# A change to a kernel

A Trainium2 kernel in raw Bass. Each change is traced through the code before it is run; then its result is given, and at the end why.

## The inputs

The reference program's inputs, by name, type and shape:

~~~text
L0_attn_x: float32 [8, 512, 128]
L0_attn_Wg: float32 [128, 128]
L0_attn_bg: float32 [128]
L0_attn_Wi: float32 [128, 128]
L0_attn_bi: float32 [128]
L0_attn_A: float32 [128]
L0_attn_Bp: float32 [128]
L0_attn_Cp: float32 [128]
L0_attn_Dp: float32 [128]
L0_attn_gamma: float32 [128]
L0_attn_beta: float32 [128]
L0_attn_Wfg: float32 [128, 128]
L0_attn_bfg: float32 [128]
L0_attn_Wfu: float32 [128, 128]
L0_attn_bfu: float32 [128]
L0_attn_Wfd: float32 [128, 128]
L0_attn_bfd: float32 [128]
L0_attn_Wo: float32 [128, 128]
L0_attn_bo: float32 [128]
L0_ffn_Wg: float32 [128, 12]
L0_ffn_Wup: float32 [12, 128, 512]
L0_ffn_bup: float32 [12, 512]
L0_ffn_Wdown: float32 [12, 512, 128]
L0_ffn_bdown: float32 [12, 128]
~~~

## The kernel

This version passes the check below. Parts that the changes do not touch are left out, as marked.

~~~python
from contextlib import ExitStack
import concourse.bass as bass
from concourse import mybir
F32 = mybir.dt.float32
BF16 = mybir.dt.bfloat16
F32R = mybir.dt.float32r
U32 = mybir.dt.uint32
I32 = mybir.dt.int32
ALU = mybir.AluOpType
ACT = mybir.ActivationFunctionType
AX = mybir.AxisListType
P = 128
D = 128
HID = 512
E = 12
K = 3
T = 4096
NH = 2
NT = T // P // NH
NQ = NT // 4
NTL = (K * NT * P + E * (P - 1)) // P
NG = (NTL + 3) // 4
CAP = NT * P + P
NC = 3
NYG = 12
NB = 3
START = 7
STRIDE = 7
RSQRT_SEED = float(0x5F3759DF)
class Queues:
    def __init__(self, sems):
        self.sem = sems
        self.q = {e: [] for e in sems}
        self.n = {e: 0 for e in sems}
        self.landed = {}
    def op(self, e, fn, *waits):
        self.n[e] += 1
        self.q[e].append((waits, fn, self.sem[e], 1))
        return self.sem[e], self.n[e]
    def dma(self, e, fn, sem, *waits):
        self.landed[sem.name] = self.landed.get(sem.name, 0) + 16
        self.q[e].append((waits, fn, sem, 16))
        return sem, self.landed[sem.name]
    def do(self, e, fn, *waits):
        self.q[e].append((waits, fn, None, 0))
    def wait(self, e, *waits):
        self.q[e].append((waits, None, None, 0))
    def emit(self, e, eng):
        seen = {}
        for waits, fn, sem, by in self.q[e]:
            for s, v in waits:
                if seen.get(s.name, 0) < v:
                    eng.wait_ge(s, v)
                    seen[s.name] = v
            if fn is not None:
                i = fn(eng)
                if sem is not None:
                    i.then_inc(sem, by)
def macaron_kernel(nc, a, out):
    with ExitStack() as ctx:
        def sb(name, shape, dt=F32):
            return ctx.enter_context(nc.sbuf_tensor(name, shape, dt))
        def sem(name):
            return ctx.enter_context(nc.semaphore(name))
        psum = [ctx.enter_context(nc.psum_tensor(f"ps{i}", [P, 512], F32)) for i in range(8)]
        xs = [nc.dram_tensor(f"xs{h}", [E * CAP, D], F32, kind="Internal").ap() for h in range(NH)]
        ys = [nc.dram_tensor(f"ys{h}", [NTL * P, D], F32, kind="Internal").ap() for h in range(NH)]
        WH, WL = sb("WH", [P, E, HID], F32R), sb("WL", [P, E, HID], F32R)
        WD = sb("WD", [P, E, HID])
        B3, D3 = sb("B3", [3, E, HID], BF16), sb("D3", [3, E, D], BF16)
        one3 = sb("one3", [3, P], BF16)
        X = sb("X", [P, NH * NT, D])
        XN = [sb(f"XN{h}", [P, NT, D]) for h in range(NH)]
# ... lines 74 to 80 left out
        ident = sb("ident", [P, P])
        LT = sb("LT", [P, P], BF16)
# ... lines 83 to 91 left out
        chains = []
# ... lines 93 to 103 left out
        V = [sb(f"V{h}", [P, NT, 8]) for h in range(NH)]
        dV, eV = sb("dV", [P, NT, K]), sb("eV", [P, NT, K])
        sV, rV = sb("sV", [P, NT]), sb("rV", [P, NT])
        WK = [sb(f"WK{h}", [P, NT, K]) for h in range(NH)]
        OH = [sb(f"OH{h}", [P, K, NT, E], BF16) for h in range(NH)]
        SX = [sb(f"SX{h}", [P, K, NT], U32) for h in range(NH)]
        SXF = [sb(f"SXF{h}", [P, K, NT]) for h in range(NH)]
        SY = [sb(f"SY{h}", [P, K, NT], U32) for h in range(NH)]
        RC = [sb(f"RC{h}", [P, 2, E]) for h in range(NH)]
# ... lines 113 to 117 left out
        eW = [sb(f"eW{h}", [1, NTL], U32) for h in range(NH)]
        eD = [sb(f"eD{h}", [1, NTL], U32) for h in range(NH)]
        eR = [sb(f"eR{h}", [1, NTL], U32) for h in range(NH)]
        eP = [sb(f"eP{h}", [1, E], U32) for h in range(NH)]
        xl = [sb(f"xl{i}", [P, 4, D]) for i in range(2)]
        xTh = [sb(f"xTh{i}", [P, 512], F32R) for i in range(2)]
        xTl = [sb(f"xTl{i}", [P, 512], F32R) for i in range(2)]
        G = [sb(f"G{i}", [P, 512]) for i in range(NB)]
        hT = [sb(f"hT{i}", [P, 512]) for i in range(NB)]
        Ys = [sb(f"Ys{i}", [P, 4, D]) for i in range(2)]
        YG = sb("YG", [P, NYG, D])
        s_eng = {e: sem("s_" + e) for e in ("pe", "dve", "act", "pool")}
        Q = Queues({**s_eng, "sp": s_eng["pe"]})
        op, dma = Q.op, Q.dma
# ... lines 132 to 135 left out
        s_xl = [sem(f"s_xl{i}") for i in range(2)]
        s_ys = [sem(f"s_ys{i}") for i in range(2)]
# ... lines 138 to 154 left out
        def load_up(x):
            t_up[x] = dma("sp", lambda e: e.dma_start(stage[x % 6][:], a["ffn_Wup"][x]), s_up[x % 6],
                          *stage_free.get(x - 6, []))
# ... lines 158 to 179 left out
        t_lt = op("pool", lambda e: e.memset(ones[:], 1.0))
# ... lines 181 to 186 left out
        def split_weights():
            for x in range(E):
                t = op("act", lambda e, x=x: e.activation(WH[:, x, :], stage[x % 6][:], ACT.Copy), t_up[x])
                t = op("dve", lambda e, x=x: e.tensor_tensor(WL[:, x, :], stage[x % 6][:], WH[:, x, :].bitcast(F32),
                                                             ALU.subtract), t, t_up[x])
                stage_free[x] = [t]
                if x + 6 < E:
                    load_up(x + 6)
            t_split = t
            for n in range(3):
                t = op("dve", lambda e, n=n: e.tensor_copy(bp[n], br[n]), t_br, t)
                if n < 2:
                    t2 = op("dve", lambda e, n=n: e.tensor_tensor(br[n + 1], br[n], bp[n], ALU.subtract), t)
                dma("sp", lambda e, n=n: e.dma_start(B3[n:n + 1, :, :], bp[n][:, 0:HID]), s_b3, t)
                t_b3 = dma("sp", lambda e, n=n: e.dma_start(D3[n:n + 1, :, :], bp[n][:, HID:HID + D]), s_b3, t)
                t = t2
            return t_split, t_b3
        def attn_consts():
            op("dve", lambda e: e.tensor_scalar(bgh[:], vec["bg"][:], 0.5, None, ALU.mult), t_v)
            op("dve", lambda e: e.tensor_scalar(bfgh[:], vec["bfg"][:], 0.5, None, ALU.mult))
            op("dve", lambda e: e.tensor_scalar(cD[:], vec["Dp"][:], 0.5, None, ALU.mult))
            t = op("dve", lambda e: e.tensor_tensor(bc[:], vec["Bp"][:], vec["Cp"][:], ALU.mult))
            op("dve", lambda e: e.tensor_scalar(cB[:], bc[:], 0.5, None, ALU.mult), t)
            t = op("dve", lambda e: e.memset(Arep[:], 0.0))
            return op("dve", lambda e: e.tensor_scalar(Arep[:], Arep[:], vec["A"][:, 0:1], None, ALU.add), t)
# ... lines 212 to 214 left out
        def bank():
            b = turn[0] % len(side_banks)
            turn[0] += 1
            return b, side_banks[b], bank_free[b]
        tokX = {g: [t_x[g]] for g in range(NH * NQ)}
        tokSX, tokSY = [[], []], [[], []]
        tokRC, t_tab, t_scat, t_load = [[], []], [None, None], [[], []], [[], []]
        t_ys, t_gat = [[], []], [[], []]
        t_pad = [None, None]
        def norm_rows(c, src, dst, eps, ready, dst_free=()):
            def stats(e):
                for j in range(4):
                    i = e.bn_stats(c.st6[:, j, :], src[j])
                return i
            def aggr(e):
                for j in range(4):
                    i = e.bn_aggr(c.mv[:, j, :], c.st6[:, j, :])
                return i
            t = op("dve", stats, *ready)
            t = op("dve", aggr, t)
            t = op("dve", lambda e: e.tensor_scalar(c.v1[:], c.mv[:, :, 1], eps, None, ALU.add), t)
            t = op("dve", lambda e: e.tensor_scalar(c.na[:].bitcast(U32), c.v1[:].bitcast(U32), 1, None,
                                                    ALU.logical_shift_right), t)
            t = op("dve", lambda e: e.tensor_scalar(c.nr[:].bitcast(I32), c.na[:].bitcast(I32), -1.0, RSQRT_SEED,
                                                    ALU.mult, ALU.add), t)
            for _ in range(3):
                t = op("dve", lambda e: e.tensor_tensor(c.na[:], c.nr[:], c.nr[:], ALU.mult), t)
                t = op("dve", lambda e: e.scalar_tensor_tensor(c.nb[:], c.na[:], -0.5, c.v1[:], ALU.mult, ALU.mult), t)
                t = op("dve", lambda e: e.scalar_tensor_tensor(c.nr[:], c.nb[:], 1.5, c.nr[:], ALU.add, ALU.mult), t)
            def scale(e):
                for j in range(4):
                    i = e.tensor_scalar(dst[j], src[j], c.mv[:, j, 0:1], c.nr[:, j:j + 1], ALU.subtract, ALU.mult)
                return i
            return op("dve", scale, t, *dst_free)
        def turn4(src, ready):
            b, ps, free = bank()
            def go(e):
                for j in range(4):
                    i = e.transpose(ps[:, j * P:(j + 1) * P], src[j], ident[:])
                return i
            return b, ps, op("pe", go, t_id, *ready, *free)
        def side_mm(w, rhs, ready):
            b, ps, free = bank()
            return b, ps, op("pe", lambda e: e.matmul(ps[:], w[:], rhs[:], start=True, stop=True), *ready, *free)
        def route_quad(c, h, q):
            g = h * NQ + q
            dst = [XN[h][:, 4 * q + j, :] for j in range(4)]
            t_xn = norm_rows(c, [X[:, 4 * g + j, :] for j in range(4)], dst, 1e-5, tokX[g] + c.done, t_scat[h])
            yield
            yield
            b, ps, t = turn4(dst, [t_xn])
            tc = op("act", lambda e, ps=ps: e.activation(c.sT[:], ps[:], ACT.Copy), t)
            bank_free[b] = [tc]
            yield
            b, lg, free = bank()
            def logits(e):
                for j in range(4):
                    i = e.matmul(lg[:, j * E:(j + 1) * E], c.sT[:, j * P:(j + 1) * P], wgate[:], start=True, stop=True)
                return i
            t = op("pe", logits, tc, t_wg, *free)
            t = op("dve", lambda e: e.tensor_copy(c.L[:], lg[:, 0:4 * E].rearrange("p (t e) -> p t e", e=E)), t)
            bank_free[b] = [t]
            v = V[h][:, 4 * q:4 * q + 4, :]
            def maxes(e):
                for j in range(4):
                    i = e.max(v[:, j, :], c.L[:, j, :])
                return i
            def idxs(e):
                for j in range(4):
                    i = e.max_index(c.IX[:, j, :], v[:, j, :], c.L[:, j, :])
                return i
            t = op("dve", maxes, t, *tokSY[h])
            t = op("dve", idxs, t)
            t = op("dve", lambda e: e.tensor_copy(c.IF[:], c.IX[:, :, 0:K]), t)
            yield
            oh = [OH[h][:, k, 4 * q:4 * q + 4, :] for k in range(K)]
            def hot(e):
                for k in range(K):
                    i = e.tensor_tensor(oh[k], c.IF[:, :, k:k + 1].to_broadcast([P, 4, E]),
                                        io12[:, :].rearrange("p (o e) -> p o e", o=1).to_broadcast([P, 4, E]),
                                        ALU.is_equal)
                return i
            t = op("dve", hot, t, t_cst, *tokSY[h])
            t = op("dve", lambda e: e.tensor_tensor(c.M01[:], oh[0], oh[1], ALU.add), t)
            t = op("dve", lambda e: e.tensor_tensor(c.M[:], c.M01[:], oh[2], ALU.add), t)
            yield
            yield
            b, ct, free = bank()
            def count(e):
                m = c.M[:, :, :].rearrange("p t e -> p (t e)")
                e.matmul(ct[:, 0:4 * E], LT[:], m, start=True, stop=True)
                for j in range(3):
                    e.matmul(ct[:, (j + 1) * E:4 * E].rearrange("p (t e) -> p t e", e=E), ones[:],
                             c.M[:, j:j + 1, :].to_broadcast([P, 3 - j, E]),
                             start=False, stop=True, skip_group_check=True)
                for j in range(4):
                    i = e.matmul(ct[:, 4 * E:5 * E], ones[:], c.M[:, j, :], start=(j == 0), stop=(j == 3))
                return i
            tp = op("pe", count, t, t_lt, *free)
            yield
            before = cap[:] if q == 0 else RC[h][:, (q - 1) % 2, :]
            t = op("dve", lambda e: e.tensor_tensor(
                c.SL2[:], ct[:, 0:4 * E].rearrange("p (t e) -> p t e", e=E),
                before.rearrange("p (o e) -> p o e", o=1).to_broadcast([P, 4, E]), ALU.add), tp, *tokRC[h])
            tokRC[h] = [op("dve", lambda e: e.tensor_tensor(RC[h][:, q % 2, :], ct[:, 4 * E:5 * E], before, ALU.add),
                           *tokRC[h], *tokSY[h])]
            bank_free[b] = list(tokRC[h])
            t = op("dve", lambda e: e.tensor_tensor(
                c.tk[:, :, :, :].rearrange("p k t e -> p k (t e)"),
# ... lines 324 to 327 left out
            t = op("dve", lambda e: e.tensor_copy(SX[h][:, :, 4 * q:4 * q + 4], SXF[h][:, :, 4 * q:4 * q + 4]), t,
                   *t_scat[h])
            tokSX[h] = [t]
            c.done = [t]
            for j in range(4):
                for k in range(K):
                    x = dma("pool", lambda e, j=j, k=k: e.indirect_dma_start(
                        xs[h], bass.IndirectOffsetOnAxis(SX[h][:, k, 4 * q + j:4 * q + j + 1], 0),
                        XN[h][:, 4 * q + j, :], None, bounds_check=E * CAP - 1, oob_is_err=False),
                        s_sc[h], t, t_xn, *t_load[h])
            if q == NQ - 1:
                t_scat[h] = [x]
            yield
        def route_tail(h):
            last = RC[h][:, (NQ - 1) % 2, :]
            t = op("dve", lambda e: e.tensor_tensor(cnt[:], last, cap[:], ALU.subtract), *tokRC[h])
            op("dve", lambda e: e.tensor_copy(eP[h][:], last[0:1, :]))
            t = op("dve", lambda e: e.tensor_tensor(
                gt[:], cnt[:, :].rearrange("p (e o) -> p e o", o=1).to_broadcast([P, E, NT]),
                ioc[:, :].rearrange("p (o t) -> p o t", o=1).to_broadcast([P, E, NT]), ALU.is_gt), t)
            t = op("dve", lambda e: e.tensor_reduce(nte[:], gt[:], AX.X, ALU.add), t)
            t = op("dve", lambda e: e.tensor_tensor_scan(end[:], one12[:], nte[:], 0.0, ALU.mult, ALU.add), t)
            op("dve", lambda e: e.tensor_scalar(enl[:], end[:], -1.0, None, ALU.add), t)
            t = op("dve", lambda e: e.tensor_tensor(base[:], end[:], nte[:], ALU.subtract), t)
            td = op("dve", lambda e: e.scalar_tensor_tensor(dlt[:], base[:], float(P), cap[:], ALU.mult, ALU.subtract), t)
            t = op("dve", lambda e: e.tensor_scalar(ie[:], iotl[:], enl[0:1, E - 1:E], None, ALU.min), td)
            t = op("dve", lambda e: e.tensor_tensor(
                ge[:], ie[:, :].rearrange("p (i o) -> p i o", o=1).to_broadcast([1, NTL, E]),
                end[0:1, :].rearrange("p (o e) -> p o e", o=1).to_broadcast([1, NTL, E]), ALU.is_ge), t)
            t = op("dve", lambda e: e.tensor_reduce(EF[:], ge[:], AX.X, ALU.add), t)
            op("dve", lambda e: e.tensor_scalar(eW[h][:], EF[:], float(HID), None, ALU.mult), t)
            op("dve", lambda e: e.tensor_scalar(eD[h][:], EF[:], float(D), None, ALU.mult))
            t = op("dve", lambda e: e.tensor_tensor(
                oe[:], EF[:, :].rearrange("p (i o) -> p i o", o=1).to_broadcast([1, NTL, E]),
                io12[0:1, :].rearrange("p (o e) -> p o e", o=1).to_broadcast([1, NTL, E]), ALU.is_equal), t)
            t = op("dve", lambda e: e.tensor_tensor(
                ge[:], oe[:], dlt[0:1, :].rearrange("p (o e) -> p o e", o=1).to_broadcast([1, NTL, E]), ALU.mult), t)
            t = op("dve", lambda e: e.tensor_reduce(RF[:], ge[:], AX.X, ALU.add), t)
            t_tab[h] = op("dve", lambda e: e.scalar_tensor_tensor(eR[h][:], ie[:], float(P), RF[:], ALU.mult, ALU.subtract), t)
            yield
            t = op("dve", lambda e: e.tensor_tensor(
                tky[:, :, :, :].rearrange("p k t e -> p (k t) e"), OH[h][:, :, :, :].rearrange("p k t e -> p (k t) e"),
                dlt[:, :].rearrange("p (o e) -> p o e", o=1).to_broadcast([P, K * NT, E]), ALU.mult), td)
            t2 = op("dve", lambda e: e.tensor_tensor(
                dV[:], V[h][:, :, 0:K], V[h][:, :, 0:1].to_broadcast([P, NT, K]), ALU.subtract))
            t2 = op("act", lambda e: e.activation(eV[:], dV[:], ACT.Exp), t2)
            yield
            t2 = op("dve", lambda e: e.tensor_reduce(sV[:], eV[:], AX.X, ALU.add), t2)
            t2 = op("dve", lambda e: e.reciprocal(rV[:], sV[:]), t2)
            op("dve", lambda e: e.scalar_tensor_tensor(
                WK[h][:], eV[:], 0.5, rV[:, :].rearrange("p (t o) -> p t o", o=1).to_broadcast([P, NT, K]),
                ALU.mult, ALU.mult), t2)
            t = op("dve", lambda e: e.tensor_reduce(SYF[:], tky[:], AX.X, ALU.add), t)
            tokSY[h] = [op("dve", lambda e: e.tensor_tensor(SY[h][:], SYF[:], SXF[h][:], ALU.add), t, *t_gat[h])]
            def pads(e):
                _, v = nc.values_load_multi_w_load_instructions(
                    eP[h][0:1, :], engines=(e.engine,), min_val=0, max_val=E * CAP - P,
                    skip_runtime_bounds_check_because=COUNTS)
                regs[("pad", h)] = v
            Q.do("sp", pads, t_tab[h])
            for x in range(E):
                t_pad[h] = dma("sp", lambda e, x=x: e.dma_start(
                    xs[h][bass.ds(regs[("pad", h)][x], P), :], zero[:]), s_pad[h], t_zero, *t_load[h])
            yield
        COUNTS = "worked out on the chip from counts of at most a half's tokens"
        regs = {}
        xl_free, xT_free, H_free, Ys_free = ([[], []] for _ in range(4))
        G_free, hT_free = ([[] for _ in range(NB)] for _ in range(2))
        XT_free, HT_free, Y_free = [], [], []
        xT_ready = [None, None]
        t_G, t_hT = {}, {}
        def flat(x):
            return x[:, :, :].rearrange("p e n -> p (e n)")
        def ffn(h):
            HB, HTB, XTB, YB = psum[0:2], psum[2], psum[3], psum[4]
            UH, UL, DN, UB, DB = (flat(x) for x in (WH, WL, WD, B3, D3))
            ysv = ys[h].rearrange("(t p) d -> p t d", p=P)
            t_x_in = {}
            def size(g):
                return min(4, NTL - 4 * g)
            def registers(e, name, table, g, top):
                def go(eng):
                    _, v = nc.values_load_multi_w_load_instructions(
                        table[0:1, 4 * g:4 * g + size(g)], engines=(eng.engine,), min_val=0, max_val=top,
                        skip_runtime_bounds_check_because=COUNTS)
                    for j in range(size(g)):
                        regs[(name, 4 * g + j)] = v[j]
                Q.do(e, go, t_tab[h])
            def load(g):
                registers("sp", "row", eR[h], g, E * CAP - P)
                for j in range(size(g)):
                    t_x_in[g] = dma("sp", lambda e, j=j: e.dma_start(
                        xl[g % 2][:, j, :], xs[h][bass.ds(regs[("row", 4 * g + j)], P), :]),
                        s_xl[g % 2], *t_scat[h], t_pad[h], *xl_free[g % 2])
            def turn_x(g):
                n = size(g)
                def go(e):
                    for j in range(n):
                        i = e.transpose(XTB[:, j * P:(j + 1) * P], xl[g % 2][:, j, :], ident[:])
                    return i
                t = op("pe", go, t_x_in[g], *XT_free)
                xl_free[g % 2] = [t]
                t = op("act", lambda e: e.activation(xTh[g % 2][:, 0:n * P], XTB[:, 0:n * P], ACT.Copy), t, *xT_free[g % 2])
                t = op("dve", lambda e: e.tensor_tensor(
                    xTl[g % 2][:, 0:n * P], XTB[:, 0:n * P], xTh[g % 2][:, 0:n * P].bitcast(F32), ALU.subtract), t)
                XT_free[:] = [t]
                xT_ready[g % 2] = t
            def up(i):
                g, j, b = i // 4, i % 4, i % 2
                hi, lo = xTh[g % 2][:, j * P:(j + 1) * P], xTl[g % 2][:, j * P:(j + 1) * P]
                def go(e):
                    r = regs[("w", i)]
                    e.matmul(HB[b][:], hi, UH[:, bass.ds(r, HID)], start=True, stop=False)
                    e.matmul(HB[b][:], hi, UL[:, bass.ds(r, HID)], start=False, stop=False)
                    e.matmul(HB[b][:], lo, UH[:, bass.ds(r, HID)], start=False, stop=False)
                    return e.matmul(HB[b][:], one3[:], UB[:, bass.ds(r, HID)], start=False, stop=True)
                t = op("pe", go, xT_ready[g % 2], t_w, t_split, t_b3, t_lt, *H_free[b])
                xT_free[g % 2] = [t]
                t = op("act", lambda e: e.activation(G[i % NB][:], HB[b][:], ACT.Gelu), t, *G_free[i % NB])
                H_free[b] = [t]
                t_G[i] = t
            def turn_h(i):
                b = i % NB
                def go(e):
                    for c in range(4):
                        x = e.transpose(HTB[:, c * P:(c + 1) * P], G[b][:, c * P:(c + 1) * P], ident[:])
                    return x
                t = op("pe", go, t_G[i], *HT_free)
                G_free[b] = [t]
                t = op("act", lambda e: e.activation(hT[b][:], HTB[:], ACT.Copy), t, *hT_free[b])
                HT_free[:] = [t]
                t_hT[i] = t
            def down(i):
                g, j, b = i // 4, i % 4, i % NB
                n = size(g)
                def go(e):
                    r = regs[("w", i)]
                    for c in range(4):
                        e.matmul(YB[:, 0:P], hT[b][:, c * P:(c + 1) * P], DN[:, bass.ds(r + c * P, P)],
                                 start=(c == 0), stop=False)
                    return e.matmul(YB[:, 0:P], one3[:], DB[:, bass.ds(regs[("d", i)], D)], start=False, stop=True)
                t = op("pe", go, t_hT[i], *Y_free)
                hT_free[b] = [t]
                t = op("act", lambda e: e.activation(Ys[g % 2][:, j, :], YB[:, 0:P], ACT.Copy), t, *Ys_free[g % 2])
                Y_free[:] = [t]
                if j == n - 1:
                    Ys_free[g % 2] = [dma("sp", lambda e: e.dma_start(
                        ysv[:, 4 * g:4 * g + n, :], Ys[g % 2][:, 0:n, :]), s_ys[g % 2], t, *t_gat[h])]
            def group_registers(g):
                registers("pe", "w", eW[h], g, HID * (E - 1))
                registers("pe", "d", eD[h], g, D * (E - 1))
            load(0)
            group_registers(0)
            for i in range(NTL + 4):
                g = i // 4 + 1
                if i < NTL:
                    if i == 0:
                        turn_x(0)
                        load(1)
                    up(i)
                if 2 <= i < NTL + 2:
                    turn_h(i - 2)
                if i >= 4:
                    down(i - 4)
                if i % 4 == 2 and g < NG:
                    turn_x(g)
                    group_registers(g)
                    if g + 1 < NG:
                        load(g + 1)
                yield
            t_ys[h] = [Ys_free[0][0], Ys_free[1][0]]
            t_load[h] = [xl_free[0][0], xl_free[1][0]]
        yg_free = [[] for _ in range(NYG)]
        t_in = {}
        def gather(h, q):
            for k in range(K):
                for j in range(4):
                    s = (12 * q + 4 * k + j) % NYG
                    t_in[(q, k, j)] = dma("pool", lambda e, k=k, j=j, s=s: e.indirect_dma_start(
                        YG[:, s, :], None, ys[h], bass.IndirectOffsetOnAxis(SY[h][:, k, 4 * q + j:4 * q + j + 1], 0),
                        bounds_check=NTL * P - 1, oob_is_err=False), s_yg[s], *t_ys[h], *tokSY[h], *yg_free[s])
            t_gat[h] = [t_in[(q, k, j)] for k in range(K) for j in range(4)]
        def combine(h, q):
            g = h * NQ + q
            ts = tokX[g]
            for k in range(K):
                now = []
                for j in range(4):
                    s = (12 * q + 4 * k + j) % NYG
                    x = op("dve", lambda e, k=k, j=j, s=s: e.scalar_tensor_tensor(
                        X[:, 4 * g + j, :], YG[:, s, :], WK[h][:, 4 * q + j, k:k + 1], X[:, 4 * g + j, :],
                        ALU.mult, ALU.add), t_in[(q, k, j)], *(ts if k == 0 else [ts[j]]))
                    yg_free[s] = [x]
                    now.append(x)
                ts = now
            tokX[g] = ts
        def attn(c, g):
            h, q = g // NQ, g % NQ
            xrq = [XN[h][:, 4 * q + j, :] for j in range(4)]
            t = norm_rows(c, [X[:, 4 * g + j, :] for j in range(4)], xrq, 1e-5, tokX[g] + c.done, t_scat[h])
            yield
            yield
            b, ps, t = turn4(xrq, [t])
            tx = op("act", lambda e, ps=ps: e.activation(c.sT[:], ps[:], ACT.Copy), t)
            bank_free[b] = [tx]
            yield
            def gated(wa, ba, bah, wb, bb, ready):
                b, ps, t = side_mm(wat[wa], c.sT, ready)
                tt = op("act", lambda e: e.activation(c.tg[:], ps[:], ACT.Tanh, bias=bah[:, 0:1], scale=0.5), t)
                ta = op("act", lambda e: e.activation(c.ag[:], ps[:], ACT.Identity, bias=vec[ba][:, 0:1]))
                bank_free[b] = [ta]
                b2, ps2, t2 = side_mm(wat[wb], c.sT, ready)
                yield
                t = op("dve", lambda e: e.scalar_tensor_tensor(c.ag[:], ps2[:], vec[bb][:, 0:1], c.ag[:], ALU.add,
                                                               ALU.mult), t2, ta)
                bank_free[b2] = [t]
                return op("dve", lambda e: e.scalar_tensor_tensor(c.u2[:], c.tg[:], 1.0, c.ag[:], ALU.add, ALU.mult), t, tt)
            tu = yield from gated("Wg", "bg", bgh, "Wi", "bi", [tx, t_v, t_acst])
            tw = op("act", lambda e: e.activation(c.ag[:], c.u2[:], ACT.Copy, scale=cD[:, 0:1]), tu)
            t = op("dve", lambda e: e.tensor_tensor_scan(c.tg[:], Arep[:], c.u2[:], 0.0, ALU.mult, ALU.add), tu)
            t = op("dve", lambda e: e.scalar_tensor_tensor(c.tg[:], c.tg[:], cB[:, 0:1], c.ag[:], ALU.mult, ALU.add), t, tw)
            yield
            yield
            b, ps, t = turn4([c.tg[:, j * P:(j + 1) * P] for j in range(4)], [t])
            yield
            t = norm_rows(c, [ps[:, j * P:(j + 1) * P] for j in range(4)], xrq, 1e-3, [t])
            bank_free[b] = [t]
            yield
            yield
            b, ps, t = turn4(xrq, [t])
            tx = op("act", lambda e, ps=ps: e.activation(c.sT[:], ps[:], ACT.Identity, bias=vec["beta"][:, 0:1],
                                                         scale=vec["gamma"][:, 0:1]), t)
            bank_free[b] = [tx]
            yield
            tu = yield from gated("Wfg", "bfg", bfgh, "Wfu", "bfu", [tx])
            yield
            b, ps, t = side_mm(wat["Wfd"], c.u2, [tu])
            to = op("act", lambda e, ps=ps: e.activation(c.sT[:], ps[:], ACT.Identity, bias=vec["bfd"][:, 0:1], scale=0.5), t)
            bank_free[b] = [to]
            yield
            b, po, free = bank()
            def outp(e):
                for j in range(4):
                    i = e.matmul(po[:, j * P:(j + 1) * P], c.sT[:, j * P:(j + 1) * P], wat["Wo"][:], start=True, stop=True)
                return i
            t = op("pe", outp, to, *free)
            yield
            Xf = X[:, 4 * g:4 * g + 4, :]
            tmp = c.tg[:, :].rearrange("p (t d) -> p t d", d=D)
            t = op("dve", lambda e: e.tensor_tensor(
                tmp, po[:, :].rearrange("p (t d) -> p t d", d=D),
                boB[:, :].rearrange("p (o d) -> p o d", o=1).to_broadcast([P, 4, D]), ALU.add), t)
            bank_free[b] = [t]
            t = op("dve", lambda e: e.tensor_tensor(Xf, Xf, tmp, ALU.add), t)
            tokX[g] = [t]
            c.done = [t]
        def chain(h, q):
            c = chains[q % NC]
            combine(h, q)
            yield
            yield from attn(c, h * NQ + q)
            yield from route_quad(c, h, q)
        def side(h):
            gather(h, 0)
            live, started, n = [], 0, 0
            while started < NQ or live:
                n += 1
                if started < NQ and n >= START + STRIDE * started:
                    live.append(chain(h, started))
                    next(live[-1])
                    started += 1
                    if started < NQ:
                        gather(h, started)
                for x in list(live):
                    if next(x, live) is live:
                        live.remove(x)
                yield
            yield from route_tail(h)
        def first(h):
            for q in range(NQ):
                yield from route_quad(chains[q % NC], h, q)
            yield from route_tail(h)
        def final(h):
            for q in range(NQ):
                gather(h, q)
                combine(h, q)
                g = h * NQ + q
                t_out.append(dma("sp", lambda e, g=g: e.dma_start(ov[:, 4 * g:4 * g + 4, :], X[:, 4 * g:4 * g + 4, :]),
                                 s_out, *tokX[g]))
                for _ in range(START):
                    yield
        def run(*gens):
            gens = list(gens)
            while gens:
                for x in list(gens):
                    if next(x, gens) is gens:
                        gens.remove(x)
        t_out = []
        run(first(0))
        t_split, t_b3 = split_weights()
        t_acst = attn_consts()
        run(ffn(0), first(1))
        run(ffn(1), side(0))
        run(ffn(0), side(1))
        run(ffn(1), final(0))
        run(final(1))
        Q.wait("sp", t_out[-1])
        block = ctx.enter_context(nc.Block())
        @block.sync
        def _(e):
            Q.emit("sp", e)
        @block.tensor
        def _(e):
            Q.emit("pe", e)
        @block.vector
        def _(e):
            Q.emit("dve", e)
        @block.scalar
        def _(e):
            Q.emit("act", e)
        @block.gpsimd
        def _(e):
            Q.emit("pool", e)
_ATTN = ["Wg", "bg", "Wi", "bi", "A", "Bp", "Cp", "Dp", "gamma", "beta", "Wfg", "bfg", "Wfu", "bfu", "Wfd", "bfd",
         "Wo", "bo"]
_INS = ["L0_attn_x"] + [f"L0_attn_{n}" for n in _ATTN] + [f"L0_ffn_{n}" for n in ("Wg", "Wup", "bup", "Wdown", "bdown")]
def kernel(**inputs):
# ... lines 655 to 660 left out
    for name in _INS:
# ... lines 662 to 664 left out
        args[key] = nc.dram_tensor(f"in_{name}_dram", x.shape, _mybir.dt.from_np(x.dtype), kind="ExternalInput").ap()
    out = nc.dram_tensor("out_0_dram", (8, 512, 128), _mybir.dt.float32, kind="ExternalOutput").ap()
# ... lines 667 to 670 left out
~~~

## The check

Each version is built for the chip and then run in the instruction-level simulator with its race detector on. The run must end, and the outputs must be finite and agree with the reference within bounds. A version can fail by a data race, a semaphore race, a deadlock, NaN or inf, wrong values, a read of memory that it has not written, or a refusal by the build. The simulator fills memory that was never written with NaN and refuses most reads of bytes that still belong to an earlier tile. The race detector takes semaphore waits and drains, with what follows from them, as order. Queue order serves between TensorE's matmuls and transposes, except in the row-tile case below; on another engine it does not order a compute instruction's write after an earlier compute instruction's read, whatever the distance. It also counts as data races, when nothing orders them, two engines on one PSUM bank and 32-partition quadrant, reads included; two matmuls from different row tiles of one tiling mode into one bank and quadrant; and two Pool instructions in which different Q7 cores both read or both write the same 16 partitions, the cores being counted from each operand's start partition. A wait on an engine's compute instruction covers its earlier compute instructions. Most reads of SBUF or PSUM bytes last written under another tensor's name are refused, padding included.

## Change 1, to the kernel above

~~~diff
--- before.py
+++ after.py
@@ -24,8 +24,12 @@
 NC = 3
 NYG = 12
 NB = 3
-START = 7
-STRIDE = 7
+START = 6
+STRIDE = 6
+TILE = 2.3
+SLOW = 1.2
+LATE = 1.0
+AHEAD = 12
 RSQRT_SEED = float(0x5F3759DF)
 class Queues:
     def __init__(self, sems):
@@ -260,12 +264,11 @@
             g = h * NQ + q
             dst = [XN[h][:, 4 * q + j, :] for j in range(4)]
             t_xn = norm_rows(c, [X[:, 4 * g + j, :] for j in range(4)], dst, 1e-5, tokX[g] + c.done, t_scat[h])
-            yield
-            yield
+            yield 4.5
             b, ps, t = turn4(dst, [t_xn])
             tc = op("act", lambda e, ps=ps: e.activation(c.sT[:], ps[:], ACT.Copy), t)
             bank_free[b] = [tc]
-            yield
+            yield 0
             b, lg, free = bank()
             def logits(e):
                 for j in range(4):
@@ -286,7 +289,7 @@
             t = op("dve", maxes, t, *tokSY[h])
             t = op("dve", idxs, t)
             t = op("dve", lambda e: e.tensor_copy(c.IF[:], c.IX[:, :, 0:K]), t)
-            yield
+            yield 1.5
             oh = [OH[h][:, k, 4 * q:4 * q + 4, :] for k in range(K)]
             def hot(e):
                 for k in range(K):
@@ -297,8 +300,7 @@
             t = op("dve", hot, t, t_cst, *tokSY[h])
             t = op("dve", lambda e: e.tensor_tensor(c.M01[:], oh[0], oh[1], ALU.add), t)
             t = op("dve", lambda e: e.tensor_tensor(c.M[:], c.M01[:], oh[2], ALU.add), t)
-            yield
-            yield
+            yield 1.0
             b, ct, free = bank()
             def count(e):
                 m = c.M[:, :, :].rearrange("p t e -> p (t e)")
@@ -311,7 +313,7 @@
                     i = e.matmul(ct[:, 4 * E:5 * E], ones[:], c.M[:, j, :], start=(j == 0), stop=(j == 3))
                 return i
             tp = op("pe", count, t, t_lt, *free)
-            yield
+            yield 0
             before = cap[:] if q == 0 else RC[h][:, (q - 1) % 2, :]
             t = op("dve", lambda e: e.tensor_tensor(
                 c.SL2[:], ct[:, 0:4 * E].rearrange("p (t e) -> p t e", e=E),
@@ -337,7 +339,7 @@
                         s_sc[h], t, t_xn, *t_load[h])
             if q == NQ - 1:
                 t_scat[h] = [x]
-            yield
+            yield 1.5
         def route_tail(h):
             last = RC[h][:, (NQ - 1) % 2, :]
             t = op("dve", lambda e: e.tensor_tensor(cnt[:], last, cap[:], ALU.subtract), *tokRC[h])
@@ -364,14 +366,14 @@
                 ge[:], oe[:], dlt[0:1, :].rearrange("p (o e) -> p o e", o=1).to_broadcast([1, NTL, E]), ALU.mult), t)
             t = op("dve", lambda e: e.tensor_reduce(RF[:], ge[:], AX.X, ALU.add), t)
             t_tab[h] = op("dve", lambda e: e.scalar_tensor_tensor(eR[h][:], ie[:], float(P), RF[:], ALU.mult, ALU.subtract), t)
-            yield
+            yield 7
             t = op("dve", lambda e: e.tensor_tensor(
                 tky[:, :, :, :].rearrange("p k t e -> p (k t) e"), OH[h][:, :, :, :].rearrange("p k t e -> p (k t) e"),
                 dlt[:, :].rearrange("p (o e) -> p o e", o=1).to_broadcast([P, K * NT, E]), ALU.mult), td)
             t2 = op("dve", lambda e: e.tensor_tensor(
                 dV[:], V[h][:, :, 0:K], V[h][:, :, 0:1].to_broadcast([P, NT, K]), ALU.subtract))
             t2 = op("act", lambda e: e.activation(eV[:], dV[:], ACT.Exp), t2)
-            yield
+            yield 1.5
             t2 = op("dve", lambda e: e.tensor_reduce(sV[:], eV[:], AX.X, ALU.add), t2)
             t2 = op("dve", lambda e: e.reciprocal(rV[:], sV[:]), t2)
             op("dve", lambda e: e.scalar_tensor_tensor(
@@ -388,7 +390,7 @@
             for x in range(E):
                 t_pad[h] = dma("sp", lambda e, x=x: e.dma_start(
                     xs[h][bass.ds(regs[("pad", h)][x], P), :], zero[:]), s_pad[h], t_zero, *t_load[h])
-            yield
+            yield 1.5
         COUNTS = "worked out on the chip from counts of at most a half's tokens"
         regs = {}
         xl_free, xT_free, H_free, Ys_free = ([[], []] for _ in range(4))
@@ -398,51 +400,60 @@
         t_G, t_hT = {}, {}
         def flat(x):
             return x[:, :, :].rearrange("p e n -> p (e n)")
-        def ffn(h):
+        def ffn(halves):
             HB, HTB, XTB, YB = psum[0:2], psum[2], psum[3], psum[4]
             UH, UL, DN, UB, DB = (flat(x) for x in (WH, WL, WD, B3, D3))
-            ysv = ys[h].rearrange("(t p) d -> p t d", p=P)
             t_x_in = {}
+            groups = [(n, h, g) for n, h in enumerate(halves) for g in range(NG)]
+            tiles = [(m, h, 4 * g + j) for m, (n, h, g) in enumerate(groups) for j in range(min(4, NTL - 4 * g))]
             def size(g):
                 return min(4, NTL - 4 * g)
-            def registers(e, name, table, g, top):
+            def registers(e, name, table, m, top):
+                n, h, g = groups[m]
                 def go(eng):
                     _, v = nc.values_load_multi_w_load_instructions(
-                        table[0:1, 4 * g:4 * g + size(g)], engines=(eng.engine,), min_val=0, max_val=top,
+                        table[h][0:1, 4 * g:4 * g + size(g)], engines=(eng.engine,), min_val=0, max_val=top,
                         skip_runtime_bounds_check_because=COUNTS)
                     for j in range(size(g)):
-                        regs[(name, 4 * g + j)] = v[j]
+                        regs[(name, m, j)] = v[j]
                 Q.do(e, go, t_tab[h])
-            def load(g):
-                registers("sp", "row", eR[h], g, E * CAP - P)
+            def load(m):
+                n, h, g = groups[m]
+                registers("sp", "row", eR, m, E * CAP - P)
                 for j in range(size(g)):
-                    t_x_in[g] = dma("sp", lambda e, j=j: e.dma_start(
-                        xl[g % 2][:, j, :], xs[h][bass.ds(regs[("row", 4 * g + j)], P), :]),
-                        s_xl[g % 2], *t_scat[h], t_pad[h], *xl_free[g % 2])
-            def turn_x(g):
-                n = size(g)
+                    t_x_in[m] = dma("sp", lambda e, j=j: e.dma_start(
+                        xl[m % 2][:, j, :], xs[h][bass.ds(regs[("row", m, j)], P), :]),
+                        s_xl[m % 2], *t_scat[h], t_pad[h], *xl_free[m % 2])
+            def turn_x(m):
+                n, h, g = groups[m]
+                w = size(g) * P
                 def go(e):
-                    for j in range(n):
-                        i = e.transpose(XTB[:, j * P:(j + 1) * P], xl[g % 2][:, j, :], ident[:])
+                    for j in range(size(g)):
+                        i = e.transpose(XTB[:, j * P:(j + 1) * P], xl[m % 2][:, j, :], ident[:])
                     return i
-                t = op("pe", go, t_x_in[g], *XT_free)
-                xl_free[g % 2] = [t]
-                t = op("act", lambda e: e.activation(xTh[g % 2][:, 0:n * P], XTB[:, 0:n * P], ACT.Copy), t, *xT_free[g % 2])
+                t = op("pe", go, t_x_in[m], *XT_free)
+                xl_free[m % 2] = [t]
+                if g == NG - 1:
+                    t_load[h] = [t]
+                t = op("act", lambda e: e.activation(xTh[m % 2][:, 0:w], XTB[:, 0:w], ACT.Copy), t, *xT_free[m % 2])
                 t = op("dve", lambda e: e.tensor_tensor(
-                    xTl[g % 2][:, 0:n * P], XTB[:, 0:n * P], xTh[g % 2][:, 0:n * P].bitcast(F32), ALU.subtract), t)
+                    xTl[m % 2][:, 0:w], XTB[:, 0:w], xTh[m % 2][:, 0:w].bitcast(F32), ALU.subtract), t)
                 XT_free[:] = [t]
-                xT_ready[g % 2] = t
+                xT_ready[m % 2] = t
+                registers("pe", "w", eW, m, HID * (E - 1))
+                registers("pe", "d", eD, m, D * (E - 1))
             def up(i):
-                g, j, b = i // 4, i % 4, i % 2
-                hi, lo = xTh[g % 2][:, j * P:(j + 1) * P], xTl[g % 2][:, j * P:(j + 1) * P]
+                m, h, k = tiles[i]
+                j, b = k % 4, i % 2
+                hi, lo = xTh[m % 2][:, j * P:(j + 1) * P], xTl[m % 2][:, j * P:(j + 1) * P]
                 def go(e):
-                    r = regs[("w", i)]
+                    r = regs[("w", m, j)]
                     e.matmul(HB[b][:], hi, UH[:, bass.ds(r, HID)], start=True, stop=False)
                     e.matmul(HB[b][:], hi, UL[:, bass.ds(r, HID)], start=False, stop=False)
                     e.matmul(HB[b][:], lo, UH[:, bass.ds(r, HID)], start=False, stop=False)
                     return e.matmul(HB[b][:], one3[:], UB[:, bass.ds(r, HID)], start=False, stop=True)
-                t = op("pe", go, xT_ready[g % 2], t_w, t_split, t_b3, t_lt, *H_free[b])
-                xT_free[g % 2] = [t]
+                t = op("pe", go, xT_ready[m % 2], t_w, t_split, t_b3, t_lt, *H_free[b])
+                xT_free[m % 2] = [t]
                 t = op("act", lambda e: e.activation(G[i % NB][:], HB[b][:], ACT.Gelu), t, *G_free[i % NB])
                 H_free[b] = [t]
                 t_G[i] = t
@@ -458,45 +469,42 @@
                 HT_free[:] = [t]
                 t_hT[i] = t
             def down(i):
-                g, j, b = i // 4, i % 4, i % NB
+                m, h, k = tiles[i]
+                g, j, b = k // 4, k % 4, i % NB
                 n = size(g)
                 def go(e):
-                    r = regs[("w", i)]
+                    r = regs[("w", m, j)]
                     for c in range(4):
                         e.matmul(YB[:, 0:P], hT[b][:, c * P:(c + 1) * P], DN[:, bass.ds(r + c * P, P)],
                                  start=(c == 0), stop=False)
-                    return e.matmul(YB[:, 0:P], one3[:], DB[:, bass.ds(regs[("d", i)], D)], start=False, stop=True)
+                    return e.matmul(YB[:, 0:P], one3[:], DB[:, bass.ds(regs[("d", m, j)], D)], start=False, stop=True)
                 t = op("pe", go, t_hT[i], *Y_free)
                 hT_free[b] = [t]
-                t = op("act", lambda e: e.activation(Ys[g % 2][:, j, :], YB[:, 0:P], ACT.Copy), t, *Ys_free[g % 2])
+                t = op("act", lambda e: e.activation(Ys[m % 2][:, j, :], YB[:, 0:P], ACT.Copy), t, *Ys_free[m % 2])
                 Y_free[:] = [t]
                 if j == n - 1:
-                    Ys_free[g % 2] = [dma("sp", lambda e: e.dma_start(
-                        ysv[:, 4 * g:4 * g + n, :], Ys[g % 2][:, 0:n, :]), s_ys[g % 2], t, *t_gat[h])]
-            def group_registers(g):
-                registers("pe", "w", eW[h], g, HID * (E - 1))
-                registers("pe", "d", eD[h], g, D * (E - 1))
+                    ysv = ys[h].rearrange("(t p) d -> p t d", p=P)
+                    Ys_free[m % 2] = [dma("act", lambda e: e.dma_start(
+                        ysv[:, 4 * g:4 * g + n, :], Ys[m % 2][:, 0:n, :]), s_ys[m % 2], t, *t_gat[h])]
+                    if g == NG - 1:
+                        t_ys[h] = Ys_free[0] + Ys_free[1]
             load(0)
-            group_registers(0)
-            for i in range(NTL + 4):
-                g = i // 4 + 1
-                if i < NTL:
-                    if i == 0:
-                        turn_x(0)
-                        load(1)
+            turn_x(0)
+            load(1)
+            for i in range(len(tiles) + 4):
+                if i < len(tiles):
+                    m, h, k = tiles[i]
                     up(i)
-                if 2 <= i < NTL + 2:
+                    if k % 4 == 0:
+                        if m + 2 < len(groups):
+                            load(m + 2)
+                        if m + 1 < len(groups):
+                            turn_x(m + 1)
+                if 2 <= i < len(tiles) + 2:
                     turn_h(i - 2)
                 if i >= 4:
                     down(i - 4)
-                if i % 4 == 2 and g < NG:
-                    turn_x(g)
-                    group_registers(g)
-                    if g + 1 < NG:
-                        load(g + 1)
                 yield
-            t_ys[h] = [Ys_free[0][0], Ys_free[1][0]]
-            t_load[h] = [xl_free[0][0], xl_free[1][0]]
         yg_free = [[] for _ in range(NYG)]
         t_in = {}
         def gather(h, q):
@@ -525,19 +533,18 @@
             h, q = g // NQ, g % NQ
             xrq = [XN[h][:, 4 * q + j, :] for j in range(4)]
             t = norm_rows(c, [X[:, 4 * g + j, :] for j in range(4)], xrq, 1e-5, tokX[g] + c.done, t_scat[h])
-            yield
-            yield
+            yield 4.5
             b, ps, t = turn4(xrq, [t])
             tx = op("act", lambda e, ps=ps: e.activation(c.sT[:], ps[:], ACT.Copy), t)
             bank_free[b] = [tx]
-            yield
+            yield 0
             def gated(wa, ba, bah, wb, bb, ready):
                 b, ps, t = side_mm(wat[wa], c.sT, ready)
                 tt = op("act", lambda e: e.activation(c.tg[:], ps[:], ACT.Tanh, bias=bah[:, 0:1], scale=0.5), t)
                 ta = op("act", lambda e: e.activation(c.ag[:], ps[:], ACT.Identity, bias=vec[ba][:, 0:1]))
                 bank_free[b] = [ta]
                 b2, ps2, t2 = side_mm(wat[wb], c.sT, ready)
-                yield
+                yield 0
                 t = op("dve", lambda e: e.scalar_tensor_tensor(c.ag[:], ps2[:], vec[bb][:, 0:1], c.ag[:], ALU.add,
                                                                ALU.mult), t2, ta)
                 bank_free[b2] = [t]
@@ -546,32 +553,30 @@
             tw = op("act", lambda e: e.activation(c.ag[:], c.u2[:], ACT.Copy, scale=cD[:, 0:1]), tu)
             t = op("dve", lambda e: e.tensor_tensor_scan(c.tg[:], Arep[:], c.u2[:], 0.0, ALU.mult, ALU.add), tu)
             t = op("dve", lambda e: e.scalar_tensor_tensor(c.tg[:], c.tg[:], cB[:, 0:1], c.ag[:], ALU.mult, ALU.add), t, tw)
-            yield
-            yield
+            yield 3.0
             b, ps, t = turn4([c.tg[:, j * P:(j + 1) * P] for j in range(4)], [t])
-            yield
+            yield 0
             t = norm_rows(c, [ps[:, j * P:(j + 1) * P] for j in range(4)], xrq, 1e-3, [t])
             bank_free[b] = [t]
-            yield
-            yield
+            yield 4.5
             b, ps, t = turn4(xrq, [t])
             tx = op("act", lambda e, ps=ps: e.activation(c.sT[:], ps[:], ACT.Identity, bias=vec["beta"][:, 0:1],
                                                          scale=vec["gamma"][:, 0:1]), t)
             bank_free[b] = [tx]
-            yield
+            yield 0
             tu = yield from gated("Wfg", "bfg", bfgh, "Wfu", "bfu", [tx])
-            yield
+            yield 1.4
             b, ps, t = side_mm(wat["Wfd"], c.u2, [tu])
             to = op("act", lambda e, ps=ps: e.activation(c.sT[:], ps[:], ACT.Identity, bias=vec["bfd"][:, 0:1], scale=0.5), t)
             bank_free[b] = [to]
-            yield
+            yield 0
             b, po, free = bank()
             def outp(e):
                 for j in range(4):
                     i = e.matmul(po[:, j * P:(j + 1) * P], c.sT[:, j * P:(j + 1) * P], wat["Wo"][:], start=True, stop=True)
                 return i
             t = op("pe", outp, to, *free)
-            yield
+            yield 0
             Xf = X[:, 4 * g:4 * g + 4, :]
             tmp = c.tg[:, :].rearrange("p (t d) -> p t d", d=D)
             t = op("dve", lambda e: e.tensor_tensor(
@@ -584,52 +589,80 @@
         def chain(h, q):
             c = chains[q % NC]
             combine(h, q)
-            yield
+            yield 3.3
             yield from attn(c, h * NQ + q)
+            yield 1.0
             yield from route_quad(c, h, q)
+        class Steps:
+            def __init__(self):
+                self.now, self.vector, self.live = 0.0, 0.0, []
+            def add(self, gen):
+                self.live.append([self.now, gen])
+            def tick(self):
+                self.now += TILE
+                for x in list(self.live):
+                    if x[0] <= self.now:
+                        work = next(x[1], None)
+                        if work is None:
+                            self.live.remove(x)
+                        elif work:
+                            self.vector = max(self.vector, self.now) + work * SLOW
+                            x[0] = self.vector + LATE
+                        else:
+                            x[0] = self.now + TILE
         def side(h):
+            st = Steps()
             gather(h, 0)
-            live, started, n = [], 0, 0
-            while started < NQ or live:
+            n = q = 0
+            while q < NQ or st.live:
                 n += 1
-                if started < NQ and n >= START + STRIDE * started:
-                    live.append(chain(h, started))
-                    next(live[-1])
-                    started += 1
-                    if started < NQ:
-                        gather(h, started)
-                for x in list(live):
-                    if next(x, live) is live:
-                        live.remove(x)
+                if q < NQ and n >= START + STRIDE * q and (q < NC or len(st.live) < NC):
+                    st.add(chain(h, q))
+                    q += 1
+                st.tick()
+                if q < NQ and n == START + STRIDE * (q - 1):
+                    gather(h, q)
                 yield
-            yield from route_tail(h)
+            for _ in route_tail(h):
+                yield
         def first(h):
-            for q in range(NQ):
-                yield from route_quad(chains[q % NC], h, q)
-            yield from route_tail(h)
+            st = Steps()
+            q = 0
+            while q < NQ or st.live:
+                if q < NQ and len(st.live) < NC:
+                    st.add(route_quad(chains[q % NC], h, q))
+                    q += 1
+                st.tick()
+                yield
+            for _ in route_tail(h):
+                yield
         def final(h):
             for q in range(NQ):
                 gather(h, q)
+                for _ in range(START):
+                    yield
                 combine(h, q)
                 g = h * NQ + q
                 t_out.append(dma("sp", lambda e, g=g: e.dma_start(ov[:, 4 * g:4 * g + 4, :], X[:, 4 * g:4 * g + 4, :]),
                                  s_out, *tokX[g]))
-                for _ in range(START):
-                    yield
-        def run(*gens):
-            gens = list(gens)
-            while gens:
-                for x in list(gens):
-                    if next(x, gens) is gens:
-                        gens.remove(x)
+        def run(gen):
+            for _ in gen:
+                pass
         t_out = []
         run(first(0))
         t_split, t_b3 = split_weights()
         t_acst = attn_consts()
-        run(ffn(0), first(1))
-        run(ffn(1), side(0))
-        run(ffn(0), side(1))
-        run(ffn(1), final(0))
+        experts = [0, 1, 0, 1]
+        beside = [first(1), side(0), side(1), final(0)]
+        main = ffn(experts)
+        for work in beside:
+            for _ in range(NTL - AHEAD):
+                next(main)
+                next(work, None)
+            run(work)
+            for _ in range(AHEAD):
+                next(main)
+        run(main)
         run(final(1))
         Q.wait("sp", t_out[-1])
         block = ctx.enter_context(nc.Block())
~~~

### Trace

1. The diff, hunk by hunk.
 - Constants: START and STRIDE go from 7 to 6. TILE, SLOW, LATE and AHEAD=12 are new host-side numbers.
 - route_quad, route_tail, attn, chain: bare yields become numbers of vector work. Buffers and banks keep their names.
 - ffn takes a list of halves. Groups are numbered m over all rounds, and xl, xTh, xTl, Ys, s_xl and s_ys are indexed by m%2.
 - Register loads move into turn_x, with keys (name, m, j).
 - load runs two groups ahead. turn_x(m+1) is traced at the first tile of group m.
 - The ys store moves from "sp" to "act". t_ys[h] is set inside down and t_load[h] inside turn_x.
 - Steps paces the chains. side, first and final are rewritten.
 - The driver interleaves one continuous main with four side generators.

2. Constants. NT=4096/128/2=16 and NQ=4. NTL=(3·16·128+12·127)//128=7668//128=59. NG=15, and the last group has 3 tiles. There are 60 groups and 236 tiles. Half 0 of round one holds i=0..58, half 1 i=59..117.

3. Do the loads that cross a half see finished tokens? load(m+2) is traced when k%4==0. load(15), half 1 group 0, falls at m=13, i=52. The driver makes 47 paired calls (i=0..46), then `run(work)` finishes first(1), then 12 more calls give i=47..58. So t_tab[1], t_scat[1] and t_pad[1] are set before i=52. For m=30 (half 0, round two), load falls at i=59+52=111, after `run(side(0))` at i=105. The AHEAD value closes this.

4. Register lifetime. turn_x(m+1) puts its eW and eD loads in the PE queue at group m's first tile, while down for group m-1 still follows for four tiles. Keys (name, m, j) are distinct, so the Python values do not collide. How many registers PE can hold is not shown, and no finding rests on it.

5. xl and xT reuse. load(m+2) writes xl[m%2], and its wait list is xl_free[m%2], set by turn_x(m), which was traced during group m-1 (turn_x(0) is before the loop). xTh[(m+1)%2] waits on xT_free, set by the last up of group m-1, traced before up of m's first tile. For m=0 the list is empty and the buffer unused. These lists hold current tokens.

6. The store on "act": `Ys_free[m % 2] = [dma("act", ...` waits on t, the ACT copy itself. ACT issues in order and t is the ACT semaphore, so emit inserts wait_ge before the DMA. A DMA from ACT is a legal HWDGE issue. The wait on *t_gat[h] puts gather completion in front of overwrites of ys in round two. The next copy into Ys waits on Ys_free, so the buffer is covered.

7. t_load[h] is set in turn_x when g==14, traced at m=13, i=52 for half 0. It is the PE transposes of the last group, and PE order covers the earlier groups' transposes, each of which waited for its xl load. Scatters of side(0), traced from i=59 on, read that value, so xs[0] reuse is held.

8. Now t_ys. It is set by `if g == NG - 1: t_ys[h] = Ys_free[0] + Ys_free[1]` inside down, under `j == n - 1`. The last tile of half 0 is i=58, and down(i-4) runs it when the loop index is 62. The question is when the first gather of side(0) is traced.
 The driver has made 47+12=59 calls of main, i=0..58, when it takes side(0). Then `next(main)` gives i=59 and down(55). Then `next(work, None)` enters side(0), whose second statement is `gather(h, 0)`. At this moment t_ys[0] is still the initial `[]`; it is filled three ticks later, at i=62.
 gather copies the list at trace time: `s_yg[s], *t_ys[h], *tokSY[h], *yg_free[s]`. yg_free is empty for first use. So the twelve gathers of quad 0 wait only on tokSY[0], a DVE token from route_tail of first(0), complete long before.

9. Could another path order these gathers after the ys stores? The Pool queue holds the scatters of first(1) in front. Those wait on t and t_xn, DVE tokens of the side chain, and on t_load[1], then empty. Through DVE they follow PE and ACT work traced before `run(first(1))` ended, at the latest near i=46, and ACT copies into Ys waited on stores two groups older. So early stores may be ordered transitively, but stores of the later groups of half 0 are not. Tiles 56 to 58 are stored by a DMA put on ACT's queue at i=62, after the gather was traced, and nothing makes that store wait for the gather: t_gat[0] is filled by gather(0,0), so does the store at i=62 wait on it?

10. Correction to that: down at i=62 reads *t_gat[0], which gather(0,0) has by then set, so the last store does wait for the quad-0 gathers. That orders it after the read, the wrong way round, for tiles 56..58. The stores before i=59 (down up to 54, so groups to 12, and group 13's tiles 52..55 at i=59) were traced with t_gat[0] empty. Group 13's store and the recent ones have no order with the gathers in either direction. The gathers read ys[0] at run-time rows over the whole tensor, up to `NTL * P - 1`. The Trainium skill's DMA page says that only the completion semaphore orders one DMA behind another, and no such wait is there. This is an unordered write and read of DRAM.

11. Is there a cycle? The store waits for gathers that wait on nothing later, so no deadlock follows. The data effect: quad-0 tokens can fetch ys rows of tiles about 44 to 53 before they land, in memory still unwritten in round one, which holds NaN.

12. Remaining places. gather(0,1) is traced at n=6, i=64, after t_ys[0] is set. side(1) has the same shape: first call at i=118, t_ys[1] set at i=121, so its first gather lacks the wait as well. final(0) starts at i=177 with t_ys[0] stale from round one, so its gather also misses round-two stores.

13. Side banks. count takes a bank, then `yield 0`, and bank_free is set on the next tick; the tg transposes do likewise. Two other live chains could allocate in between, and gated takes two. The number of side_banks is among the left-out lines, so this stays open and is not needed.

14. Weighing. The missing wait in gather(0,0) is fixed by the trace order and stands on every schedule. Its first symptom should be the unordered DRAM access between the ys[0] stores and the quad-0 gathers; NaN from unwritten ys rows is the next candidate. A data race is the forecast.

Verdict before the run: it fails with a data race (chance of passing: 4 in 100).

### Result

The version failed with a data race.

~~~text
RaceCondition: Single-core race (core 0)
READ(ys0) without proper synchronization with prior op WRITE(ys0) that updates s_ys1 to 32, but this READ only waited on s_ys1 >= 16. Both are SDMA packets (numbered per (queue, engine) ring, over the whole run, in the order their producers registered them): prior is packets on HWDGE queue of Activation (qActDynamicHW) engines 0,1,2,3,4,5,6,7,8,9,10,11,12,13,14,15 (#21 on engine 0); current is packet #96 on SWDGE queue 0 (qPoolDynamic) engine 0: different DMA queues, and nothing but a waited semaphore orders packets across queues. Remedy: wait the earlier DMA's semaphore before issuing the lat [cut]
Prior Instruction I-18710 : ACT DMACopy wait:S[s_act]>=81 out=[dt.float32@ys0_set+196608:[[128, 128], [16384, 4], [1, 128]]] in=[dt.float32@Ys1_set:[[512, 128], [128, 4], [1, 128]]] queue=qActDynamicHW mode=Copy oob_is_err=True cce_op=AluOpType.bypass single_packet=False ant_dge_precooked=True  update:S[s_ys1]+=16
Current Instruction I-20779 :  PL DMACopy out=[dt.float32@YG_set:[[1536, 128], [1, 128]]] in=[dt.float32@ys0_set:[[128, 7552], [1, 128]], dt.uint32@SY0_set:[[48, 128], [1, 1]], R[Pool_val_7551_20777]] queue=qPoolDynamic mode=Copy oob_is_err=False cce_op=AluOpType.bypass single_packet=False ant_dge_precooked=False  update:S[s_yg0]+=16
~~~

## Trying a fix

Step 8, with step 12 for `side(1)` and `final(0)`. The cut message pairs group 3's `ys0` store, whose completion brings `s_ys1` to 32, with quad 0's gather into `YG`, which had reached only 16. Each first gather must be traced at the fourth paired call or later.

~~~diff
--- before.py
+++ after.py
@@ -613,8 +613,9 @@
         def side(h):
             st = Steps()
-            gather(h, 0)
             n = q = 0
             while q < NQ or st.live:
                 n += 1
+                if n == 4:
+                    gather(h, 0)
                 if q < NQ and n >= START + STRIDE * q and (q < NC or len(st.live) < NC):
                     st.add(chain(h, q))
@@ -638,4 +639,6 @@
                 yield
         def final(h):
+            for _ in range(3):
+                yield
             for q in range(NQ):
                 gather(h, q)
~~~

The fourth paired calls follow main's i=62, 121 and 180, where `down` sets `t_ys` from both store semaphores, so each first gather waits for every store of its half. `combine` for quad 0 is still traced later, at n=6. The new stores wait only on earlier tokens, so no cycle appears. The remaining risk is a side bank reused while its release is still untraced; hand counting of the paced steps finds none with a likely three banks. Chance of passing: 83 in 100.

The patched version passed the check.

The run confirms that placing the first gathers of `side(0)`, `side(1)` and `final(0)` after the last stores removes the race; no run tested the three places apart, and the patched version was not run on a chip. The patch cures the fault, as real waits on the store semaphores now stand before those gathers. It traces those gathers three ticks later. "Each first gather" is too wide: `final(1)` is traced after `main` ends and has no paired call. "The new stores" is wrong as well: the patch adds no store, and what it adds are waits of gathers on stores traced earlier.

## Why change 1 failed

The rule comes from the message, "nothing but a waited semaphore orders packets across queues", and from `gather`, which copies `*t_ys[h]` when it is called, so a list filled later adds no wait.

In the unchanged kernel the same `*t_ys[h]` was safe because `run(ffn(0), first(1))` ended before `side(0)` began.

A chip would be harmed (not run): the Trainium skill's DMA page orders DMAs only by the completion semaphore, and tiles 56 to 58 are even stored behind the gathers.

The trace in hindsight. The forecast was right, and by the real cause. Step 8 decided it.

Step 11 is false where it limits the rows at risk to "tiles about 44 to 53": the message already names tiles 12 to 15 as unordered, and by steps 8 and 10 tiles 54 to 58 belong too.

Step 9's doubt about early stores is settled in part: some order reaches the first store on `s_ys1`, but not the second. By the code, the first gathers of `side(1)` and `final(0)` in step 12 have the same fault, and the patched version moves them as well. Step 13 rested on the unprinted number of side banks; the passing run shows no bank conflict. Step 4 left the register count open; both versions were built and run.

To carry over. When a loop that filled a token list at its end is merged with the next round, compare the loop index at which the list is now filled with the index at which each consumer copies it. An empty or stale list drops the wait silently.
